# A change to a kernel

A Trainium2 kernel in Tile. Each change is traced through the code before it is run; then its result is given, and at the end why.

## The inputs

From the reference program:

~~~python
kernel_name = 'mk_conv_attn_hybrid_d4_conv_nhwc96_4543e3'
~~~

The reference program's inputs, by name, type and shape:

~~~text
x: float32 [4, 64, 64, 96]
L0_conv_in_proj_w: float32 [384, 96]
L0_conv_conv_w: float32 [192, 1, 3, 3]
L0_conv_conv_b: float32 [192]
L0_conv_x_proj_w: float32 [4, 38, 192]
L0_conv_dt_w: float32 [4, 192, 6]
L0_conv_dt_b: float32 [4, 192]
L0_conv_A_logs: float32 [768, 16]
L0_conv_Ds: float32 [768]
L0_conv_ln_w: float32 [192]
L0_conv_ln_b: float32 [192]
L0_conv_out_proj_w: float32 [96, 192]
L1_conv_in_proj_w: float32 [384, 96]
L1_conv_conv_w: float32 [192, 1, 3, 3]
L1_conv_conv_b: float32 [192]
L1_conv_x_proj_weight: float32 [4, 38, 192]
L1_conv_dt_projs_weight: float32 [4, 192, 6]
L1_conv_dt_projs_bias: float32 [4, 192]
L1_conv_A_logs: float32 [768, 16]
L1_conv_Ds: float32 [768]
L1_conv_ln_gamma: float32 [192]
L1_conv_ln_beta: float32 [192]
L1_conv_out_proj_w: float32 [96, 192]
L2_attn_Wqkv: float32 [96, 288]
L2_attn_bqkv: float32 [288]
L2_attn_Wff: float32 [96, 96]
L2_attn_bff: float32 [96]
L2_ffn_W1: float32 [384, 96]
L2_ffn_b1: float32 [384]
L2_ffn_W2: float32 [96, 384]
L2_ffn_b2: float32 [96]
L3_attn_Wqkv: float32 [96, 288]
L3_attn_bqkv: float32 [288]
L3_attn_Wff: float32 [96, 96]
L3_attn_bff: float32 [96]
L3_ffn_W1: float32 [384, 96]
L3_ffn_b1: float32 [384]
L3_ffn_W2: float32 [96, 384]
L3_ffn_b2: float32 [96]
~~~

## The kernel

This version passes the check below. Parts that the changes do not touch are left out, as marked.

~~~python
from contextlib import ExitStack
import concourse.bass as bass
import concourse.tile as tile
from concourse import mybir
from concourse.masks import make_identity
from concourse._compat import with_exitstack
F32 = mybir.dt.float32
F16 = mybir.dt.float16
BF16 = mybir.dt.bfloat16
F8 = mybir.dt.float8e5
AF = mybir.ActivationFunctionType
ALU = mybir.AluOpType
C = 96
D = 192
N = 16
R = 6
K = 4
HW = 64
L = HW * HW
T = 512
NT = L // T
TB = 1024
NTB = L // TB
J = 3
NG = 2
GN = N // NG
MANUAL = {mybir.EngineType.PE, mybir.EngineType.DVE, mybir.EngineType.Activation, mybir.EngineType.Pool}
POOL_N = (1, 4, 7, 10, 13)
@with_exitstack
def kernel_body(ctx: ExitStack, tc: tile.TileContext, ins, out, layers=(0, 1, 2, 3)):
    nc = tc.nc
    NB = out.shape[0]
    wp = ctx.enter_context(tc.tile_pool(name="wp", bufs=1))
    sp = ctx.enter_context(tc.tile_pool(name="sp", bufs=1))
    ps = ctx.enter_context(tc.tile_pool(name="ps", bufs=1, space=bass.MemoryType.PSUM))
    dr = ctx.enter_context(tc.tile_pool(name="dr", bufs=1, space=bass.MemoryType.DRAM))
    def st(shape, dtype, tag, bufs, name=None):
        return sp.tile(shape, dtype, tag=tag, name=name or tag, bufs=bufs)
    def psB():
        return ps.tile([128, TB], F32, tag="psB", name="psB", bufs=2)
    def psY():
        return ps.tile([128, TB], F32, tag="psY", name="psY", bufs=1)
    def psM(shape):
        return ps.tile(shape, F32, tag="psM", name="psM", bufs=2)
    def rep(shape, name):
        return st(shape, F32, "rep", 11, name)
    def flow(shape, name, dtype=F32):
        return st(shape, dtype, "flow", 6, name)
    def part(shape, name):
        return st(shape, F32, "part", 4, name)
    def wide(shape, name):
        return st(shape, F32, "wide", 4, name)
    def thin(shape, name):
        return st(shape, F32, "thin", 3, name)
    def small(shape, name, dtype=F32):
        return st(shape, dtype, name, 2, name)
    ident = wp.tile([128, 128], F32, tag="ident", name="ident")
    make_identity(nc, ident)
    mhalf = wp.tile([128, 32], F32, tag="mhalf", name="mhalf")
    nc.vector.memset(mhalf, -0.5)
    gmat = wp.tile([C, C], F32, tag="gmat", name="gmat")
    nc.sync.dma_start(gmat, ins["c_gmat"])
    hmask = wp.tile([C, C], F32, tag="hmask", name="hmask")
    nc.sync.dma_start(hmask, ins["c_hmask"])
# ... lines 65 to 68 left out
    sel = wp.tile([96, N, 128], BF16, tag="sel", name="sel")
# ... lines 70 to 75 left out
    ident8 = wp.tile([128, 128], F8, tag="ident8", name="ident8")
    nc.vector.tensor_copy(ident8, ident, saturate=False)
    fold = wp.tile([128, 64], F32, tag="fold", name="fold")
    nc.vector.tensor_add(fold, ident[:, 0:64], ident[:, 64:128])
    minus = wp.tile([96, 2 * N], BF16, tag="minus", name="minus")
    nc.vector.tensor_scalar_mul(minus, m32[0:96], -1.0)
    def per_channel(name, cols, src, tag):
        t = wp.tile([128, J, cols], F32, tag=tag, name=tag)
        for i in range(2):
            nc.sync.dma_start(t[64 * i : 64 * i + 64], src.rearrange("(j c) k -> c j k", c=64))
        return t
    def scan_weights(li):
        p = f"L{li}_"
        a = wp.tile([128, K, J, N // 2], F32, tag=p + "a", name=p + "a")
        for h in range(2):
            for k in range(K):
                for j in range(J):
                    nc.sync.dma_start(
                        a[64 * h : 64 * h + 64, k, j],
                        ins[p + "alog"][k].rearrange("(j c) (q h) -> h j c q", c=64, h=2)[h, j],
                    )
        nc.scalar.activation(a, a, AF.Exp)
        nc.vector.tensor_scalar_mul(a, a, -1.0)
        return {"a": a, "dtb": per_channel("dtb", K, ins[p + "dtb"], p + "dtb")}
    W = {li: scan_weights(li) for li in layers if li < 2}
    def conv_weights(li):
        p = f"L{li}_"
        w = {"cb": per_channel("cb", 1, ins[p + "cb"], p + "cb")}
        wf = w["wf"] = st([C, 9, D], F32, "wf", 1)
        nc.sync.dma_start(wf, ins[p + "cw"].partition_broadcast(C))
        wx = thin([C, D], "wx")
        nc.sync.dma_start(wx, ins[p + "win"][:, 0:D])
        nc.vector.tensor_mul(wf, wf, wx.unsqueeze(1).broadcast_to([C, 9, D]))
        wz = w["wz"] = st([C, D], F32, "wz", 1)
        nc.sync.dma_start(wz, ins[p + "win"][:, D:])
        return w
    def tail_weights(li):
        p = f"L{li}_"
        lnw, lnb, ds = (per_channel(n, m, ins[p + n], p + n) for n, m in (("lnw", 1), ("lnb", 1), ("ds", K)))
        ow = st([128, J, C], F32, "w1", 1, "ow")
        dsum = small([128, J, 1], "dsum")
        dg = st([128, J, 128], F32, "dg", 1)
        for i in range(2):
            nc.sync.dma_start(ow[64 * i : 64 * i + 64], ins[p + "ow"].rearrange("(j c) o -> c j o", c=64))
        nc.vector.reduce_sum(dsum, ds, axis=mybir.AxisListType.X)
        for j in range(J):
            nc.vector.tensor_scalar_mul(dg[:, j, :], ident, dsum[:, j, :])
        return {"ow": ow, "lnw": lnw, "lnb": lnb, "dg": dg}
    def mlp_weights():
        at = [li for li in layers if li >= 2]
        n = max(len(at), 1)
        w1 = st([C, n, 4 * C], F8, "wz", 1, "w1q")
        b1f = st([128, n, 3], F32, "b1f", 1)
        held = st([128, n * (6 * C + 1) + n * 3 * C // 4], F32, "wf", 1, "pj")
        pj = held[:, 0 : n * (6 * C + 1)].rearrange("p (n c) -> p n c", n=n)
        w2 = held[:, n * (6 * C + 1) :].bitcast(F8).rearrange("p (n m c) -> p n m c", n=n, m=3)
        def quantized(q, src, shape):
            t = wide(shape, "wq")
            nc.sync.dma_start(t, src)
            yield False
            yield False
            nc.vector.tensor_copy(q, t, saturate=False)
        for a, li in enumerate(at):
            p = f"L{li}_"
            nc.sync.dma_start(pj[0:C, a, 0 : 2 * C], ins[p + "wqkv"][:, C:])
            nc.sync.dma_start(pj[C : C + 1, a, 0 : 2 * C], ins[p + "bqkv"][:, C:])
            nc.sync.dma_start(pj[0 : C + 1, a, 2 * C : 3 * C + 1], ins[p + "wqt"])
            nc.sync.dma_start(pj[0:C, a, 3 * C + 1 : 4 * C + 1], ins[p + "wff"])
            nc.sync.dma_start(pj[C : C + 1, a, 4 * C + 1 : 5 * C + 1], ins[p + "bff"])
            yield from quantized(w1[:, a], ins[p + "w1"], [C, 4 * C])
            yield from quantized(w2[:, a], ins[p + "w2"].rearrange("(m p) c -> p m c", p=128), [128, 3, C])
            b1 = small([128, 3], "b1q", F8)
            yield from quantized(b1, ins[p + "b1"], [128, 3])
            nc.vector.tensor_copy(b1f[:, a], b1)
            b2 = small([128, C], "b2q", F8)
            yield from quantized(b2, ins[p + "b2"].partition_broadcast(128), [128, C])
            nc.vector.tensor_copy(pj[:, a, 5 * C + 1 :], b2)
            W[li] = {"pj": pj[0 : C + 1, a], "w1": w1[:, a], "w2": w2[:, a], "b1f": b1f[:, a],
                     "b2f": pj[:, a, 5 * C + 1 :]}
    MORE = 2
    eps = wp.tile([128, 1], F32, tag="eps", name="eps")
    nc.vector.memset(eps, 1e-5)
    def conv_pieces(w, xin, xc, zg, done):
        norms = []
        for i in range(2):
            stats = small([C, NT, 6], "gst")
            for t in range(NT):
                xb = thin([C, T], "xb")
                nc.sync.dma_start(xb, xin[i][:, t * T : (t + 1) * T])
                if t:
                    yield False
                nc.vector.bn_stats(stats[:, t, :], xb)
            mv = small([C, 2], "gmv")
            nc.vector.bn_aggr(mv, stats)
            yield False
# ... lines 171 to 188 left out
            shift = small([C, 1], f"gshift{i}")
            nc.vector.scalar_tensor_tensor(shift, mean, -1.0, scale, ALU.mult, ALU.mult)
            norms.append((scale, shift))
        rows = T // HW
        def load(t):
            pads = []
            for i in range(2):
                r0, r1 = t * rows - 1, (t + 1) * rows + 1
                lo, hi = max(r0, 0), min(r1, HW)
                pad = wide([C, rows + 2, HW + 2], "pad")
                nc.vector.memset(pad[:, :, 0:1], 0.0)
                nc.vector.memset(pad[:, :, HW + 1 : HW + 2], 0.0)
                if lo > r0:
                    nc.vector.memset(pad[:, 0, 1 : HW + 1], 0.0)
                if hi < r1:
                    nc.vector.memset(pad[:, rows + 1, 1 : HW + 1], 0.0)
                inner = pad[:, lo - r0 : hi - r0, 1 : HW + 1]
                nc.sync.dma_start(inner, xin[i][:, lo * HW : hi * HW].rearrange("p (r c) -> p r c", c=HW))
                pads.append((pad, inner))
            return pads
        coming = load(0)
# ... lines 210 to 239 left out
                if j == J - 1:
                    done[0] += 1
                yield False
    def tail_pieces(w, units, y, xc, zg, xin, xout, tokens, wide=wide, thin=thin, psM=psM):
        U = 256
        for t in units:
            while t * U >= flushed(y):
                yield False
            tt = slice(t * U, (t + 1) * U)
            yu, xu, yt, zu = (wide([128, J, U], n) for n in ("yu", "xu", "yt", "zu"))
            yt = yt.rearrange("p j (q c) -> p (j q c)", q=2).rearrange("p (q i j c) -> p q i j c", q=2, i=2, j=J)
            yn = yu.rearrange("p j c -> p (j c)").rearrange("p (q j i c) -> p q j i c", q=2, j=J, i=2)
            nc.sync.dma_start(yu, y[:, :, tt])
            nc.sync.dma_start(xu, xc[:, :, tt])
            nc.sync.dma_start(zu, zg[:, :, tt])
            xr = st([C, 2, U], F32, "xr", 1)
            for i in range(2):
                nc.sync.dma_start(xr[:, i, :], xin[i][:, tt])
            yield False
            yield False
            tot, nmean, dev = (small([128, 4], n) for n in ("ytot", "ynm", "ydev"))
            def statistics(q, pt):
                for i in range(2):
                    c = slice(2 * q + i, 2 * q + i + 1)
                    nc.scalar.activation(
                        yt[:, q, i], pt[:, i].rearrange("p (j c) -> p j c", j=J), AF.Copy, accum_out=tot[:, c]
                    )
                c = slice(2 * q, 2 * q + 2)
                nc.scalar.activation(nmean[:, c], tot[:, c], AF.Copy, scale=-1.0 / D)
                for i in range(2):
                    c = slice(2 * q + i, 2 * q + i + 1)
                    nc.scalar.activation(
                        pt[:, i], pt[:, i], AF.Square, bias=nmean[:, c], accum_out=dev[:, c]
                    )
            for q in range(2):
                tok = slice(q * 128, (q + 1) * 128)
                pt = psM([128, 2, D])
                for j in range(J):
                    o = pt[:, :, 64 * j : 64 * j + 64]
                    nc.tensor.matmul(o, yu[:, j, tok], ident, start=True, stop=False)
                    nc.tensor.matmul(o, xu[:, j, tok], w["dg"][:, j, :], start=False, stop=True)
                if q:
                    statistics(0, pts)
                pts = pt
# ... lines 284 to 292 left out
            yield False
            def normalize(q):
                for i in range(2):
                    c = 2 * q + i
                    nc.scalar.activation(
                        yn[:, q, :, i, :], yt[:, q, i], AF.Identity, bias=nb[:, c : c + 1], scale=rstd[:, c : c + 1]
                    )
            normalize(0)
            yield False
            for q in range(2):
                tok = slice(q * 128, (q + 1) * 128)
                at = slice(t * U + q * 128, t * U + (q + 1) * 128)
                pn = psM([128, J, 128])
                for j in range(J):
                    nc.tensor.transpose(pn[:, j, :], yn[:, q, j].rearrange("p i c -> p (i c)"), ident)
                yield True
                for j in range(J):
                    nc.scalar.activation(
                        pn[:, j, :], pn[:, j, :], AF.Identity, bias=w["lnb"][:, j, :], scale=w["lnw"][:, j, :]
                    )
                yield True
                yield True
                gt = thin([128, J, 128], "gt")
                nc.vector.tensor_mul(gt, pn, zu[:, :, tok])
                if q == 0:
                    normalize(1)
                yield True
                xo = thin([128, 2, C] if tokens else [C, 2, 128], "xn")
                pos = [None, None]
                for i in range(2):
                    half = slice(64 * i, 64 * i + 64)
                    po = pos[i] = psM([128, C] if tokens else [C, 128])
                    if tokens:
                        nc.tensor.matmul(po, xr[:, i, tok], ident[0:C, 0:C], start=True, stop=False)
                    else:
                        nc.tensor.matmul(po, ident[0:C, 0:C], xr[:, i, tok], start=True, stop=False)
                    for j in range(J):
                        g, o = gt[half, j, :], w["ow"][half, j, :]
                        g, o = (g, o) if tokens else (o, g)
                        nc.tensor.matmul(po, g, o, start=False, stop=(j == J - 1))
                yield True
                for i in range(2):
                    nc.scalar.copy(xo[:, i, :], pos[i])
                    nc.sync.dma_start(xout[i][at] if tokens else xout[i][:, at], xo[:, i, :])
            if tokens:
                ready[0] = t + 1
    def pieces(li, k, t):
        if li == 0:
            if k in (0, 2):
                tt = t if k == 0 else NTB - 1 - t
                img = lambda v: v[:, tt * TB : (tt + 1) * TB]
                view = lambda v: v if k == 0 else v[:, ::-1]
                return img, [(view, lambda o: o)], lambda py, v: [
                    (py[:, s * T : (s + 1) * T], view(v)[:, s * T : (s + 1) * T]) for s in range(2)
                ]
            cols = TB // HW
            tt = t if k == 1 else NTB - 1 - t
            img = lambda v: v.rearrange("p (h w) -> p h w", w=HW)[:, :, tt * cols : (tt + 1) * cols]
            def view(v):
                v = v.rearrange("p h w -> p w h")
                return v if k == 1 else v[:, ::-1, ::-1]
            return img, [(view, lambda o: o.rearrange("p (w h) -> p w h", h=HW))], lambda py, v: [
                (py[:, s * T : (s + 1) * T], view(v)[:, s * cols // 2 : (s + 1) * cols // 2]) for s in range(2)
            ]
        img = lambda v: v[:, t * TB : (t + 1) * TB]
        if k == 0:
            return img, [(lambda v: v, lambda o: o)], None
        s = 1 << k
        n = TB // (s * HW)
        def by_row(r):
            return (
                lambda v: v.rearrange("p (a i b j) -> p i a b j", i=s, j=s, b=HW // s)[:, r],
                lambda o: o.rearrange("p (a b i j) -> p i a b j", i=s, j=s, b=HW // s)[:, r],
            )
        def by_band(a):
            return (
                lambda v: v.rearrange("p (a i b j) -> p a b i j", i=s, j=s, b=HW // s)[:, a],
                lambda o: o.rearrange("p (a b i j) -> p a b i j", i=s, j=s, b=HW // s)[:, a],
            )
        def resumed(py, v):
            v = v.rearrange("p (a i b j) -> p a b i j", i=s, j=s, b=HW // s)
            return [(py[:, a * TB // n : (a + 1) * TB // n], v[:, a]) for a in range(n)]
        return img, [by_row(r) for r in range(s)] if s < n else [by_band(a) for a in range(n)], resumed
    def imaged(li, k, v):
        return v.rearrange("p (h w) -> p h w", h=HW) if li == 0 and k in (1, 3) else v
    def prepare(ph, k, t):
        li = phases[ph][0]
        img, views, resumed = pieces(li, k, t)
# ... lines 381 to 383 left out
        raws, pps, rests, pds = [], [], [], []
        taken = {}
        def weights():
            if t == 0:
                xp = st([128, J, 76], F32, "xp", 1)
                nc.sync.dma_start(xp, ins[f"L{li}_xp"][k])
                dtw = st([76, J, 128], F32, "dtw", 1)
                nc.sync.dma_start(dtw[64:76], ins[f"L{li}_dtw"][k])
                order[0] = (xp, dtw)
        def load(j):
            if k == 0:
                xs.append(st([128, TB], F32, "xs", 3))
                nc.sync.dma_start(xs[j], img(xcd[ph][:, j, :]))
                return
            r = imaged(li, k, st([128, TB], F32, "delta", 3, "xraw"))
            nc.sync.dma_start(r, img(xcd[ph][:, j, :]))
            raws.append(r)
        def permute(j):
            xs.append(st([128, TB], F32, "xs", 3))
            for src, dst in views:
                nc.scalar.copy(dst(xs[j]), src(raws[j]))
        def project(s, j):
            if j == 0:
                pps.append(psM([76, T]))
            nc.tensor.matmul(
                pps[s], order[0][0][:, j, :], xs[j][:, halves[s]], start=(j == 0), stop=(j == J - 1)
            )
        def rows(s):
            if s == 0:
                p["parts"] = st([96, TB], BF16, "spB", 2)
                p["bc"] = dr.tile([4 * N, TB], F32, tag="bc", name="bc", bufs=2)
# ... lines 415 to 417 left out
        def cut(s, q):
            of = taken.pop(s) if q else pps[s][0 : 2 * N]
            nc.scalar.copy(p["parts"][32 * q : 32 * q + 32, halves[s]], of)
        def take(s, q):
            of = taken[s] = psM([2 * N, T])
            part = slice(0, 32 * q + 32)
            nc.tensor.matmul(of, ident[0 : 2 * N, 0 : 2 * N], rests[s][0 : 2 * N], start=True, stop=False)
            nc.tensor.matmul(of, minus[part], p["parts"][part, halves[s]], start=False, stop=True)
        def steps(s, j):
            pds.append(psM([128, T]))
            nc.tensor.matmul(
                pds[-1], order[0][1][64:76, j, :], rests[s][64:76], start=True, stop=True
            )
        def biased(s, j):
            if s == 0:
                deltas.append(st([128, TB], F32, "delta", 3))
            nc.scalar.activation(
                deltas[j][:, halves[s]], pds[J * s + j], AF.Identity, bias=W[li]["dtb"][:, j, k : k + 1]
            )
        def softplus():
            for j in range(J):
                nc.scalar.activation(deltas[j], deltas[j], AF.Softplus)
        def inputs(j):
            nc.gpsimd.tensor_mul(xs[j], deltas[j], xs[j])
        def twice(key, j, i, h):
            if i == 0 and h == 0:
                p[key][j] = [st([128, TB], F32, "dup", 12, key[:-1]) for _ in range(2)]
            of = (deltas if key == "deltas" else xs)[j]
            nc.sync.dma_start(p[key][j][i][64 * h : 64 * h + 64], of[64 * i : 64 * i + 64])
        plan = {}
        def at(place, what, *arg):
            plan.setdefault(place, []).append((what, *arg))
# ... lines 450 to 483 left out
    def spread(task):
        _, at, v, n = task
        r = reps[at, v, n] = rep([128, TB], "crep" if v else "brep")
        row = 2 * N * v + N * (n % 2) + n - n % 2
        for h in range(2):
            nc.sync.dma_start(r[64 * h : 64 * h + 64], made[at]["bc"][row + h].partition_broadcast(64))
    def begin(i):
        at, g, j, n = tiles[i]
# ... lines 492 to 499 left out
        at, g, j, n = tiles[i]
# ... lines 501 to 506 left out
    def decays(i, out):
        at, g, j, n = tiles[i]
        ph, k, t = blocks[at]
        nc.scalar.activation(
            out, made[at]["deltas"][j][n % 2], AF.Exp, scale=W[phases[ph][0]]["a"][:, k, j, n // 2 : n // 2 + 1]
        )
    def product(i):
        at, g, j, n = tiles[i]
        if n not in POOL_N:
            nc.vector.tensor_mul(scanned[i][0], scanned[i][0], made[at]["dus"][j][n % 2])
    def scan(i):
        at, g, j, n = tiles[i]
# ... lines 519 to 529 left out
    def weigh(i):
        at, g, j, n = tiles[i]
        f = scanned[i][1]
        nc.gpsimd.tensor_mul(f[:, 0:TB], f[:, 1:], reps[at, 1, n])
    def recall(i):
        at, g, j, n = tiles[i]
        ph, k, t = blocks[at]
        if k:
            sums[at, j] = imaged(phases[ph][0], k, part([128, TB], "yold"))
            nc.sync.dma_start(sums[at, j], made[at]["img"](yd[ph][:, j, :]))
    def resume(i):
        at, g, j, n = tiles[i]
        py = sums[at, g, j] = psY()
        if g == 0 and blocks[at][1] == 0:
            return
        old = sums.pop((at, j))
        if g == 0:
            parts = made[at]["resumed"](py, old)
        else:
            parts = [(py[:, s * T : (s + 1) * T], old[:, s * T : (s + 1) * T]) for s in range(2)]
        banks = len(parts) * T // TB
        for m, (o, v) in enumerate(parts):
            nc.tensor.matmul(o, ident, v, start=(m % banks == 0), stop=False)
    def gather(i):
        at, g, j, n = tiles[i]
        py = sums[at, g, j]
        two = [scanned.pop(e)[1] for e in (i - 1, i)]
        fresh = g == 0 and blocks[at][1] == 0 and n == 1
        for s in range(2):
            ss = slice(s * T, (s + 1) * T)
            for e in range(2):
                nc.tensor.matmul(
                    py[64 * e : 64 * e + 64, ss], fold, two[e][:, ss],
                    start=fresh, stop=(n == g * GN + GN - 1),
                )
    def flush(i):
        at, g, j, n = tiles[i]
        ph, k, t = blocks[at]
        py = sums.pop((at, g, j))
        if g < NG - 1:
            sums[at, j] = part([128, TB], "ysum")
            nc.scalar.copy(sums[at, j], py)
            return
        yb = imaged(phases[ph][0], k, part([128, TB], "ynew"))
        for src, dst in made[at]["views"]:
            nc.scalar.copy(src(yb), dst(py))
        nc.sync.dma_start(made[at]["img"](yd[ph][:, j, :]), yb)
    Q = TB // 128
    class Step:
        def __init__(self, engine, us, take=(), give=(), wait=(), mark=None, forks=()):
            self.engine, self.us, self.take, self.give = engine, us, take, give
            self.wait, self.mark, self.forks = wait, mark, forks
    def run(threads, pools):
# ... lines 583 to 596 left out
        while state:
# ... lines 598 to 601 left out
                pools[tag].remove(got[-1])
                s[4][tag] = got[-1]
            got = [slot[1] for slot in got]
            s[0] = at + step.us + 0.15
            if step.engine:
                busy[step.engine] = at + step.us
            for tag in step.give:
# ... lines 609 to 614 left out
            except StopIteration:
                state.remove(s)
    def normed(xt, ones):
        held = yield Step("DVE", 3.1, take=("stats",))
        ts = held[:, 0 : 6 * Q].rearrange("p (q h s) -> p q h s", h=2, s=3)
        for q in range(Q):
            nc.vector.bn_stats(ts[:, q].rearrange("p h s -> p (h s)"), xt[:, q, :])
        dif, tot, dev, rs, rstd, nb = (held[:, m * Q : m * Q + Q] for m in range(6, 12))
        nc.vector.tensor_sub(dif, ts[:, :, 0, 1], ts[:, :, 1, 1])
        nc.vector.tensor_add(tot, ts[:, :, 0, 1], ts[:, :, 1, 1])
        nc.vector.tensor_add(dev, ts[:, :, 0, 2], ts[:, :, 1, 2])
        nc.vector.scalar_tensor_tensor(dif, dif, C / 4, dif, ALU.mult, ALU.mult)
        nc.vector.tensor_add(dev, dev, dif)
        nc.vector.tensor_scalar(rs, dev, 1.0 / C, 1e-5, ALU.mult, ALU.add)
        yield Step("POOL", 1.9)
        nc.gpsimd.tensor_tensor(rstd, rs, mhalf[:, 0:Q], ALU.pow)
        nc.gpsimd.tensor_mul(tot, tot, rstd)
        to = yield Step("ACT", 3.9, take=("tn",) if ones else ("quants",))
        tn = to if ones else to[:, 3, 0 : Q * C].rearrange("p (q c) -> p q c", c=C)
        if ones:
            nc.gpsimd.memset(tn[:, :, C : C + 1], 1.0)
        nc.scalar.activation(nb, tot, AF.Copy, scale=-0.5)
        for q in range(Q):
            nc.scalar.activation(
                tn[:, q, 0:C], xt[:, q, :], AF.Identity, bias=nb[:, q : q + 1], scale=rstd[:, q : q + 1],
                **({} if ones else {"saturate": False})
            )
        pn = yield Step("PE", 2.9 if ones else 1.2, take=("psB",), give=("stats",))
        pn = pn[0 : C + ones]
        for q in range(Q):
            nc.tensor.matmul(
                pn[:, q * 128 : (q + 1) * 128], tn[:, q, :], ident if ones else ident8, start=True, stop=True
            )
        return to, pn
    def gram(b, li, t, xt, pg):
        tn, pn = yield from normed(xt, 1)
        tT = yield Step("ACT", 1.0, take=("tT",), give=("psB",))
        nc.scalar.copy(tT, pn)
        yield Step("PE", 2.2, take=("G",), give=("tn",))
        for q in range(Q):
            nc.tensor.matmul(pg, tn[:, q, :], tn[:, q, :], start=(q == 0), stop=(q == Q - 1))
        yield Step("DVE", 0.3, give=("G",), mark=("gram", b, li, t))
        if (b, li) not in begun:
# ... lines 658 to 663 left out
        for li in ends:
# ... lines 665 to 667 left out
            def product(rows, lhsT, rhs):
                nc.tensor.matmul(pg[0:rows, 0:C], lhsT, rhs, start=True, stop=True)
                return pg[0:rows, 0:C]
# ... lines 671 to 688 left out
    def attended(b, li, xt, tT):
        tag, n = ("psB", Q) if b < NB - 2 else ("psM", Q // 2)
        yield Step(None, 0.0, wait=(("mm", b, li),))
        for a in range(0, Q, n):
            po = yield Step("PE", 0.28 * n, take=(tag,), give=("tT",) if a + n == Q else ())
            po = (po if n == Q else late(po)).rearrange("p (q c) -> p q c", c=128)
            for q in range(n):
                o = (a + q) * 128
                nc.tensor.matmul(po[:, q, 0:C], tT[:, o : o + 128], mixed[b], start=True, stop=True)
            yield Step("DVE", 1.0 if n == Q else 0.6, give=(tag,))
            nc.vector.tensor_add(xt[:, a : a + n, :], po[:, :, 0:C], xt[:, a : a + n, :])
    def feed_forward(key, w, xt):
        quants, pn = yield from normed(xt, 0)
        yield Step("DVE", 1.25, give=("psB",))
        tq, hq = quants[0:C, 0], quants[:, 1:]
        nc.vector.tensor_copy(tq, pn, saturate=False)
        def hidden(m):
            ph = yield Step("PE", 0.7, take=("psB",))
            for h in range(2):
                hh = slice(h * T, (h + 1) * T)
                nc.tensor.matmul(ph[:, hh], w["w1"][:, m * 128 : (m + 1) * 128], tq[:, hh], start=True, stop=True)
            h16 = yield Step("ACT", 1.0, take=("h16",), give=("psB",))
            nc.scalar.copy(h16, ph)
            yield Step("POOL", 1.2)
            nc.gpsimd.tensor_scalar(h16, h16, w["b1f"][:, m : m + 1], 0.0, ALU.add, ALU.max)
            yield Step("DVE", 0.75, give=("h16",), mark=("hq", *key, m))
            nc.vector.tensor_copy(hq[:, m, :], h16, saturate=False)
        def outer(h):
            tag = "O" if key[0] < NB - 2 else "psM"
            pz = yield Step("PE", 1.3, take=(tag,))
            pz = (pz if tag == "O" else late(pz)).rearrange("p (q c) -> p q c", c=128)
            for q in range(4):
                a = 4 * h + q
                for m in range(3):
                    nc.tensor.matmul(
                        pz[:, q, 0:C], hq[:, m, a * 128 : (a + 1) * 128], w["w2"][:, m, :],
                        start=(m == 0), stop=(m == 2),
                    )
            o16 = yield Step("ACT", 0.5, take=("o16",), give=(tag,), mark=("o", *key, h))
            nc.scalar.copy(o16, pz[:, :, 0:C])
            yield Step("POOL", 0.95)
            nc.gpsimd.tensor_add(o16, o16, w["b2f"].unsqueeze(1).broadcast_to([128, 4, C]))
            yield Step("DVE", 0.6, give=("o16",), mark=("x", *key, h))
            xb = xt[:, 4 * h : 4 * h + 4, :]
            nc.vector.tensor_add(xb, o16, xb)
        yield Step(None, 0.0, forks=[hidden(m) for m in range(3)])
        yield Step(None, 0.0, wait=[("hq", *key, m) for m in range(3)], forks=[outer(h) for h in range(2)])
        yield Step(None, 0.0, give=("quants",), wait=[("o", *key, h) for h in range(2)])
        yield Step(None, 0.0, wait=[("x", *key, h) for h in range(2)])
    def quarter(b, t, pg):
        fresh = [("tail", 4 * t + 3)] if b >= NB - 2 else []
        xt = yield Step(None, 4.0, take=("xt",), wait=fresh)
        nc.sync.dma_start(xt, xtd[b][t * TB : (t + 1) * TB].rearrange("(a p) c -> p a c", p=128))
        for m, li in enumerate(ends):
# ... lines 743 to 748 left out
        yield Step(None, 3.0, give=("xt",))
        nc.sync.dma_start(out[b, t * TB : (t + 1) * TB].rearrange("(a p) c -> p a c", p=128), xt)
    def late(m, banks={}):
        if m not in banks:
            banks[m] = psM([128, T])
        return banks[m]
# ... lines 755 to 757 left out
    pairs = NB // 2
    last = max(li for li in layers if li < 2)
    phases = [(li, pair) for li in (0, 1) if li in layers for pair in range(pairs)]
    xcd, zgd, yd = (
        [dr.tile([128, J, L], F32, tag=f"{n}{ph}", name=f"{n}{ph}") for ph in range(len(phases))]
        for n in ("xcd", "zgd", "yd")
    )
    xd = {(li, b): dr.tile([C, L], F32, tag=f"xd{li}{b}", name=f"xd{li}{b}") for li in (0, 1) for b in range(NB)}
    xtd = [dr.tile([L, C], F32, tag=f"xtd{b}", name=f"xtd{b}") for b in range(NB)]
    xof = {b: ins["x"][b] for b in range(NB)}
    xins = []
    for li, pair in phases:
        two = (2 * pair, 2 * pair + 1)
        xins.append([xof[b] for b in two])
        xof.update({b: xd[li, b] for b in two})
    done, ready = [[0] for _ in phases], [0]
    cw, tw = {}, {}
    def conv(ph):
        li = phases[ph][0]
        if li not in cw:
            cw[li] = conv_weights(li)
        yield from conv_pieces(cw[li], xins[ph], xcd[ph], zgd[ph], done[ph])
    def flushed(y):
        return L if y is not yd[-1] else max(0, (now[0] - 8) // per - (len(blocks) - NTB)) * TB
    def tail(ph, units=range(L // 256), **slots):
        li, pair = phases[ph]
        if li not in tw:
            tw[li] = tail_weights(li)
        yield from tail_pieces(
            tw[li], units, yd[ph], xcd[ph], zgd[ph], xins[ph],
            [xtd[2 * pair + i] if li == last else xd[li, 2 * pair + i] for i in range(2)], li == last, **slots
        )
    def behind(ph):
        if ph == 0:
            yield from convs[0]
        if ph + 1 < len(phases) and ph == 0:
            yield from conv(1)
        if ph > 0:
            yield from tail(ph - 1)
            if ph + 1 < len(phases):
                yield from conv(ph + 1)
        if ph + 1 == len(phases):
            yield from mlp_weights()
            yield from tail(ph, range(rest))
    blocks = [(ph, k, t) for ph in range(len(phases)) for k in range(K) for t in range(NTB)]
    tiles = [(at, g, j, n) for at in range(len(blocks)) for g in range(NG) for j in range(J)
             for n in range(g * GN, (g + 1) * GN)]
    per = NG * J * GN
    made, reps, sums, states, scanned, order = {}, {}, {}, {}, {}, [None]
    end = len(tiles)
    now, rest = [0], (L - TB) // 256
    with tc.manual_schedule(engines=MANUAL):
        convs = [conv(0)]
        while done[0][0] < TB // T:
            next(convs[0])
        made[0], plan, kept = prepare(*blocks[0])
        for place in sorted(plan):
            for what, *arg in plan[place]:
                what(*arg)
        aside, holds, todo = None, False, {}
        def advance():
            nonlocal aside, holds
            holds = next(aside, None) if aside is not None else None
            if holds is None:
                aside = None
# ... lines 823 to 885 left out
        bank = psY()
        pg = bank[0 : C + 1, 0 : C + 1]
        def several(n, shape, dtype, tag, bufs, name):
            return [st(shape, dtype, tag, bufs, name) for _ in range(n)]
# ... lines 890 to 913 left out
    for li, (xp, dtw, dtb, lnw, lnb) in names.items():
# ... lines 915 to 921 left out
        both = np.zeros((K, 128, J, 76), np.float32)
        back = np.zeros((K, 12, J, 128), np.float32)
# ... lines 924 to 936 left out
    for li in (2, 3):
# ... lines 938 to 954 left out
def build(a, layers=(0, 1, 2, 3)):
# ... lines 956 to 959 left out
    aps = {
        k: nc.dram_tensor(f"in_{k}", v.shape, mybir.dt.from_np(v.dtype), kind="ExternalInput").ap()
        for k, v in a.items()
    }
    out = nc.dram_tensor("out_0", (a["x"].shape[0], L, C), F32, kind="ExternalOutput").ap()
    with tile.TileContext(nc) as tc:
        kernel_body(tc, aps, out, layers=layers)
    return nc, arrays
def kernel(**inputs):
    from concourse.bass_utils import run_bass_kernel_spmd as run
    a = lay_out(inputs)
    nc, arrays = build(a)
    r = run(nc, [arrays], core_ids=[0])
    return r.results[0]["out_0"].reshape(a["x"].shape[0], HW, HW, C)
~~~

## The check

Each version is built for the chip and then run in the instruction-level simulator with its race detector on. The run must end, and the outputs must be finite and agree with the reference within bounds. A version can fail by a data race, a semaphore race, a deadlock, NaN or inf, wrong values, a read of memory that it has not written, or a refusal by the build. The simulator fills memory that was never written with NaN and refuses most reads of bytes that still belong to an earlier tile. Tile gives a tile its slot at its first write; tiles of one tag take their slots in the order in which the code first writes them, while other ready work may be reordered; a deadlock over slots is found when the kernel is built.

## Change 1, to the kernel above

~~~diff
--- before.py
+++ after.py
@@ -58,6 +58,8 @@
     make_identity(nc, ident)
     mhalf = wp.tile([128, 32], F32, tag="mhalf", name="mhalf")
     nc.vector.memset(mhalf, -0.5)
+    fourth = wp.tile([128, 8], F32, tag="fourth", name="fourth")
+    nc.vector.memset(fourth, 0.25)
     gmat = wp.tile([C, C], F32, tag="gmat", name="gmat")
     nc.sync.dma_start(gmat, ins["c_gmat"])
     hmask = wp.tile([C, C], F32, tag="hmask", name="hmask")
@@ -96,31 +98,33 @@
                     )
         nc.scalar.activation(a, a, AF.Exp)
         nc.vector.tensor_scalar_mul(a, a, -1.0)
-        return {"a": a, "dtb": per_channel("dtb", K, ins[p + "dtb"], p + "dtb")}
-    W = {li: scan_weights(li) for li in layers if li < 2}
+        return {"a": a, "dtb": per_channel("dtb", K, ins[p + "dtb"], p + "dtb"),
+                "ds": per_channel("ds", K, ins[p + "ds"], p + "ds")}
+    W = {}
     def conv_weights(li):
         p = f"L{li}_"
         w = {"cb": per_channel("cb", 1, ins[p + "cb"], p + "cb")}
         wf = w["wf"] = st([C, 9, D], F32, "wf", 1)
         nc.sync.dma_start(wf, ins[p + "cw"].partition_broadcast(C))
-        wx = thin([C, D], "wx")
+        wx = st([C, D], F32, "wx", 1)
         nc.sync.dma_start(wx, ins[p + "win"][:, 0:D])
-        nc.vector.tensor_mul(wf, wf, wx.unsqueeze(1).broadcast_to([C, 9, D]))
         wz = w["wz"] = st([C, D], F32, "wz", 1)
         nc.sync.dma_start(wz, ins[p + "win"][:, D:])
+        w["join"] = lambda: nc.vector.tensor_mul(wf, wf, wx.unsqueeze(1).broadcast_to([C, 9, D]))
         return w
+    def skips(li):
+        dsum = small([128, J, 1], "dsum")
+        nc.vector.reduce_sum(dsum, W[li]["ds"], axis=mybir.AxisListType.X)
+        dg = W[li]["dg"] = st([128, J, 128], F32, "dg", 1)
+        for j in range(J):
+            nc.scalar.activation(dg[:, j, :], ident, AF.Copy, scale=dsum[:, j, :])
     def tail_weights(li):
         p = f"L{li}_"
-        lnw, lnb, ds = (per_channel(n, m, ins[p + n], p + n) for n, m in (("lnw", 1), ("lnb", 1), ("ds", K)))
+        lnw, lnb = (per_channel(n, 1, ins[p + n], p + n) for n in ("lnw", "lnb"))
         ow = st([128, J, C], F32, "w1", 1, "ow")
-        dsum = small([128, J, 1], "dsum")
-        dg = st([128, J, 128], F32, "dg", 1)
         for i in range(2):
             nc.sync.dma_start(ow[64 * i : 64 * i + 64], ins[p + "ow"].rearrange("(j c) o -> c j o", c=64))
-        nc.vector.reduce_sum(dsum, ds, axis=mybir.AxisListType.X)
-        for j in range(J):
-            nc.vector.tensor_scalar_mul(dg[:, j, :], ident, dsum[:, j, :])
-        return {"ow": ow, "lnw": lnw, "lnb": lnb, "dg": dg}
+        return {"ow": ow, "lnw": lnw, "lnb": lnb}
     def mlp_weights():
         at = [li for li in layers if li >= 2]
         n = max(len(at), 1)
@@ -157,14 +161,21 @@
     nc.vector.memset(eps, 1e-5)
     def conv_pieces(w, xin, xc, zg, done):
         norms = []
+        def part_of(n):
+            xb = wide([C, T], "xb")
+            nc.sync.dma_start(xb, xin[n // NT][:, n % NT * T : (n % NT + 1) * T])
+            return xb
+        xbs = [part_of(n) for n in range(3)]
+        yield False
+        yield False
         for i in range(2):
             stats = small([C, NT, 6], "gst")
             for t in range(NT):
-                xb = thin([C, T], "xb")
-                nc.sync.dma_start(xb, xin[i][:, t * T : (t + 1) * T])
                 if t:
                     yield False
-                nc.vector.bn_stats(stats[:, t, :], xb)
+                nc.vector.bn_stats(stats[:, t, :], xbs.pop(0))
+                if i * NT + t + 3 < 2 * NT:
+                    xbs.append(part_of(i * NT + t + 3))
             mv = small([C, 2], "gmv")
             nc.vector.bn_aggr(mv, stats)
             yield False
@@ -189,6 +200,8 @@
             shift = small([C, 1], f"gshift{i}")
             nc.vector.scalar_tensor_tensor(shift, mean, -1.0, scale, ALU.mult, ALU.mult)
             norms.append((scale, shift))
+        if "join" in w:
+            w.pop("join")()
         rows = T // HW
         def load(t):
             pads = []
@@ -240,23 +253,30 @@
                 if j == J - 1:
                     done[0] += 1
                 yield False
-    def tail_pieces(w, units, y, xc, zg, xin, xout, tokens, wide=wide, thin=thin, psM=psM):
+    def tail_pieces(w, units, y, zg, xin, xout, tokens):
         U = 256
+        def load(t):
+            tt = slice(t * U, (t + 1) * U)
+            yu, zu = (wide([128, J, U], n) for n in ("yu", "zu"))
+            nc.sync.dma_start(yu, y[:, :, tt])
+            nc.sync.dma_start(zu, zg[:, :, tt])
+            return yu, zu
+        coming = None
         for t in units:
-            while t * U >= flushed(y):
+            tt = slice(t * U, (t + 1) * U)
+            if coming is None:
+                while t * U >= flushed(y):
+                    yield False
+                coming = load(t)
                 yield False
-            tt = slice(t * U, (t + 1) * U)
-            yu, xu, yt, zu = (wide([128, J, U], n) for n in ("yu", "xu", "yt", "zu"))
+                yield False
+            (yu, zu), coming = coming, None
+            yt = wide([128, J, U], "yt")
             yt = yt.rearrange("p j (q c) -> p (j q c)", q=2).rearrange("p (q i j c) -> p q i j c", q=2, i=2, j=J)
             yn = yu.rearrange("p j c -> p (j c)").rearrange("p (q j i c) -> p q j i c", q=2, j=J, i=2)
-            nc.sync.dma_start(yu, y[:, :, tt])
-            nc.sync.dma_start(xu, xc[:, :, tt])
-            nc.sync.dma_start(zu, zg[:, :, tt])
             xr = st([C, 2, U], F32, "xr", 1)
             for i in range(2):
                 nc.sync.dma_start(xr[:, i, :], xin[i][:, tt])
-            yield False
-            yield False
             tot, nmean, dev = (small([128, 4], n) for n in ("ytot", "ynm", "ydev"))
             def statistics(q, pt):
                 for i in range(2):
@@ -272,12 +292,11 @@
                         pt[:, i], pt[:, i], AF.Square, bias=nmean[:, c], accum_out=dev[:, c]
                     )
             for q in range(2):
-                tok = slice(q * 128, (q + 1) * 128)
                 pt = psM([128, 2, D])
                 for j in range(J):
-                    o = pt[:, :, 64 * j : 64 * j + 64]
-                    nc.tensor.matmul(o, yu[:, j, tok], ident, start=True, stop=False)
-                    nc.tensor.matmul(o, xu[:, j, tok], w["dg"][:, j, :], start=False, stop=True)
+                    nc.tensor.matmul(
+                        pt[:, :, 64 * j : 64 * j + 64], yu[:, j, q * 128 : (q + 1) * 128], ident, start=True, stop=True
+                    )
                 if q:
                     statistics(0, pts)
                 pts = pt
@@ -297,45 +316,66 @@
                     nc.scalar.activation(
                         yn[:, q, :, i, :], yt[:, q, i], AF.Identity, bias=nb[:, c : c + 1], scale=rstd[:, c : c + 1]
                     )
-            normalize(0)
-            yield False
-            for q in range(2):
-                tok = slice(q * 128, (q + 1) * 128)
-                at = slice(t * U + q * 128, t * U + (q + 1) * 128)
+            def back(q):
                 pn = psM([128, J, 128])
                 for j in range(J):
                     nc.tensor.transpose(pn[:, j, :], yn[:, q, j].rearrange("p i c -> p (i c)"), ident)
-                yield True
+                return pn
+            def scaled(pn):
                 for j in range(J):
                     nc.scalar.activation(
                         pn[:, j, :], pn[:, j, :], AF.Identity, bias=w["lnb"][:, j, :], scale=w["lnw"][:, j, :]
                     )
-                yield True
-                yield True
-                gt = thin([128, J, 128], "gt")
-                nc.vector.tensor_mul(gt, pn, zu[:, :, tok])
-                if q == 0:
-                    normalize(1)
-                yield True
-                xo = thin([128, 2, C] if tokens else [C, 2, 128], "xn")
-                pos = [None, None]
+            def gate(q, pn):
+                g = zu[:, :, q * 128 : (q + 1) * 128]
+                nc.vector.tensor_mul(g, pn, g)
+            normalize(0)
+            yield False
+            pn0 = back(0)
+            normalize(1)
+            yield True
+            scaled(pn0)
+            pn1 = back(1)
+            yield True
+            scaled(pn1)
+            yield True
+            gate(0, pn0)
+            n = units.index(t) + 1
+            if n < len(units) and units[n] * U < flushed(y):
+                coming = load(units[n])
+            yield True
+            gate(1, pn1)
+            yield True
+            if tokens:
+                po = psM([128, 2, 2, 128])
+                xo = thin([128, 2, 2, C], "xn")
                 for i in range(2):
                     half = slice(64 * i, 64 * i + 64)
-                    po = pos[i] = psM([128, C] if tokens else [C, 128])
-                    if tokens:
-                        nc.tensor.matmul(po, xr[:, i, tok], ident[0:C, 0:C], start=True, stop=False)
-                    else:
-                        nc.tensor.matmul(po, ident[0:C, 0:C], xr[:, i, tok], start=True, stop=False)
+                    for q in range(2):
+                        tok = slice(q * 128, (q + 1) * 128)
+                        o = po[:, i, q, 0:C]
+                        nc.tensor.matmul(o, xr[:, i, tok], ident[0:C, 0:C], start=True, stop=False)
+                        for j in range(J):
+                            nc.tensor.matmul(o, zu[half, j, tok], w["ow"][half, j, :], start=False, stop=(j == J - 1))
+                    yield True
+                nc.scalar.copy(xo, po[:, :, :, 0:C])
+                for i in range(2):
+                    nc.sync.dma_start(xout[i][tt].rearrange("(q p) c -> p q c", p=128), xo[:, i])
+                ready[0] = t + 1
+            else:
+                xo = thin([C, 2, U], "xn")
+                pos = []
+                for i in range(2):
+                    half = slice(64 * i, 64 * i + 64)
+                    pos.append(psM([C, U]))
+                    nc.tensor.matmul(pos[i], ident[0:C, 0:C], xr[:, i, :], start=True, stop=False)
                     for j in range(J):
-                        g, o = gt[half, j, :], w["ow"][half, j, :]
-                        g, o = (g, o) if tokens else (o, g)
-                        nc.tensor.matmul(po, g, o, start=False, stop=(j == J - 1))
-                yield True
+                        nc.tensor.matmul(pos[i], w["ow"][half, j, :], zu[half, j, :], start=False, stop=(j == J - 1))
+                    yield True
                 for i in range(2):
                     nc.scalar.copy(xo[:, i, :], pos[i])
-                    nc.sync.dma_start(xout[i][at] if tokens else xout[i][:, at], xo[:, i, :])
-            if tokens:
-                ready[0] = t + 1
+                    nc.sync.dma_start(xout[i][:, tt], xo[:, i, :])
+            yield False
     def pieces(li, k, t):
         if li == 0:
             if k in (0, 2):
@@ -384,6 +424,10 @@
         raws, pps, rests, pds = [], [], [], []
         taken = {}
         def weights():
+            if li not in W:
+                W[li] = scan_weights(li)
+            if t == 0 and k == 0 and "dg" not in W[li]:
+                skips(li)
             if t == 0:
                 xp = st([128, J, 76], F32, "xp", 1)
                 nc.sync.dma_start(xp, ins[f"L{li}_xp"][k])
@@ -534,33 +578,31 @@
     def recall(i):
         at, g, j, n = tiles[i]
         ph, k, t = blocks[at]
-        if k:
-            sums[at, j] = imaged(phases[ph][0], k, part([128, TB], "yold"))
-            nc.sync.dma_start(sums[at, j], made[at]["img"](yd[ph][:, j, :]))
+        sums[at, j] = imaged(phases[ph][0], k, part([128, TB], "yold"))
+        nc.sync.dma_start(sums[at, j], made[at]["img"]((yd if k else xcd)[ph][:, j, :]))
     def resume(i):
         at, g, j, n = tiles[i]
+        ph, k, t = blocks[at]
         py = sums[at, g, j] = psY()
-        if g == 0 and blocks[at][1] == 0:
-            return
         old = sums.pop((at, j))
-        if g == 0:
+        of = W[phases[ph][0]]["dg"][:, j, :] if g == 0 and k == 0 else ident
+        if g == 0 and k:
             parts = made[at]["resumed"](py, old)
         else:
             parts = [(py[:, s * T : (s + 1) * T], old[:, s * T : (s + 1) * T]) for s in range(2)]
         banks = len(parts) * T // TB
         for m, (o, v) in enumerate(parts):
-            nc.tensor.matmul(o, ident, v, start=(m % banks == 0), stop=False)
+            nc.tensor.matmul(o, of, v, start=(m % banks == 0), stop=False)
     def gather(i):
         at, g, j, n = tiles[i]
         py = sums[at, g, j]
         two = [scanned.pop(e)[1] for e in (i - 1, i)]
-        fresh = g == 0 and blocks[at][1] == 0 and n == 1
         for s in range(2):
             ss = slice(s * T, (s + 1) * T)
             for e in range(2):
                 nc.tensor.matmul(
                     py[64 * e : 64 * e + 64, ss], fold, two[e][:, ss],
-                    start=fresh, stop=(n == g * GN + GN - 1),
+                    start=False, stop=(n == g * GN + GN - 1),
                 )
     def flush(i):
         at, g, j, n = tiles[i]
@@ -602,7 +644,7 @@
                 pools[tag].remove(got[-1])
                 s[4][tag] = got[-1]
             got = [slot[1] for slot in got]
-            s[0] = at + step.us + 0.15
+            s[0] = at + step.us + (0.4 if step.engine == "PE" else 0.15)
             if step.engine:
                 busy[step.engine] = at + step.us
             for tag in step.give:
@@ -615,18 +657,19 @@
             except StopIteration:
                 state.remove(s)
     def normed(xt, ones):
-        held = yield Step("DVE", 3.1, take=("stats",))
+        held = yield Step("DVE", 2.0, take=("stats",))
         ts = held[:, 0 : 6 * Q].rearrange("p (q h s) -> p q h s", h=2, s=3)
         for q in range(Q):
             nc.vector.bn_stats(ts[:, q].rearrange("p h s -> p (h s)"), xt[:, q, :])
+        yield Step("POOL", 3.4)
         dif, tot, dev, rs, rstd, nb = (held[:, m * Q : m * Q + Q] for m in range(6, 12))
-        nc.vector.tensor_sub(dif, ts[:, :, 0, 1], ts[:, :, 1, 1])
-        nc.vector.tensor_add(tot, ts[:, :, 0, 1], ts[:, :, 1, 1])
-        nc.vector.tensor_add(dev, ts[:, :, 0, 2], ts[:, :, 1, 2])
-        nc.vector.scalar_tensor_tensor(dif, dif, C / 4, dif, ALU.mult, ALU.mult)
-        nc.vector.tensor_add(dev, dev, dif)
-        nc.vector.tensor_scalar(rs, dev, 1.0 / C, 1e-5, ALU.mult, ALU.add)
-        yield Step("POOL", 1.9)
+        nc.gpsimd.tensor_sub(dif, ts[:, :, 0, 1], ts[:, :, 1, 1])
+        nc.gpsimd.tensor_add(tot, ts[:, :, 0, 1], ts[:, :, 1, 1])
+        nc.gpsimd.tensor_add(dev, ts[:, :, 0, 2], ts[:, :, 1, 2])
+        nc.gpsimd.tensor_mul(dif, dif, dif)
+        nc.gpsimd.tensor_scalar(dev, dev, 1.0 / C, 1e-5, ALU.mult, ALU.add)
+        nc.gpsimd.tensor_mul(dif, dif, fourth[:, 0:Q])
+        nc.gpsimd.tensor_add(rs, dev, dif)
         nc.gpsimd.tensor_tensor(rstd, rs, mhalf[:, 0:Q], ALU.pow)
         nc.gpsimd.tensor_mul(tot, tot, rstd)
         to = yield Step("ACT", 3.9, take=("tn",) if ones else ("quants",))
@@ -639,7 +682,7 @@
                 tn[:, q, 0:C], xt[:, q, :], AF.Identity, bias=nb[:, q : q + 1], scale=rstd[:, q : q + 1],
                 **({} if ones else {"saturate": False})
             )
-        pn = yield Step("PE", 2.9 if ones else 1.2, take=("psB",), give=("stats",))
+        pn = yield Step("PE", 1.5 if ones else 1.0, take=("psB",), give=("stats",))
         pn = pn[0 : C + ones]
         for q in range(Q):
             nc.tensor.matmul(
@@ -650,7 +693,7 @@
         tn, pn = yield from normed(xt, 1)
         tT = yield Step("ACT", 1.0, take=("tT",), give=("psB",))
         nc.scalar.copy(tT, pn)
-        yield Step("PE", 2.2, take=("G",), give=("tn",))
+        yield Step("PE", 1.1, take=("G",), give=("tn",))
         for q in range(Q):
             nc.tensor.matmul(pg, tn[:, q, :], tn[:, q, :], start=(q == 0), stop=(q == Q - 1))
         yield Step("DVE", 0.3, give=("G",), mark=("gram", b, li, t))
@@ -690,12 +733,12 @@
         tag, n = ("psB", Q) if b < NB - 2 else ("psM", Q // 2)
         yield Step(None, 0.0, wait=(("mm", b, li),))
         for a in range(0, Q, n):
-            po = yield Step("PE", 0.28 * n, take=(tag,), give=("tT",) if a + n == Q else ())
+            po = yield Step("PE", 0.18 * n, take=(tag,), give=("tT",) if a + n == Q else ())
             po = (po if n == Q else late(po)).rearrange("p (q c) -> p q c", c=128)
             for q in range(n):
                 o = (a + q) * 128
                 nc.tensor.matmul(po[:, q, 0:C], tT[:, o : o + 128], mixed[b], start=True, stop=True)
-            yield Step("DVE", 1.0 if n == Q else 0.6, give=(tag,))
+            yield Step("DVE", 1.0 if n == Q else 0.65, give=(tag,))
             nc.vector.tensor_add(xt[:, a : a + n, :], po[:, :, 0:C], xt[:, a : a + n, :])
     def feed_forward(key, w, xt):
         quants, pn = yield from normed(xt, 0)
@@ -709,13 +752,13 @@
                 nc.tensor.matmul(ph[:, hh], w["w1"][:, m * 128 : (m + 1) * 128], tq[:, hh], start=True, stop=True)
             h16 = yield Step("ACT", 1.0, take=("h16",), give=("psB",))
             nc.scalar.copy(h16, ph)
-            yield Step("POOL", 1.2)
-            nc.gpsimd.tensor_scalar(h16, h16, w["b1f"][:, m : m + 1], 0.0, ALU.add, ALU.max)
-            yield Step("DVE", 0.75, give=("h16",), mark=("hq", *key, m))
+            yield Step("DVE", 0.6)
+            nc.vector.tensor_scalar(h16, h16, w["b1f"][:, m : m + 1], 0.0, ALU.add, ALU.max)
+            yield Step("DVE", 0.9, give=("h16",), mark=("hq", *key, m))
             nc.vector.tensor_copy(hq[:, m, :], h16, saturate=False)
         def outer(h):
             tag = "O" if key[0] < NB - 2 else "psM"
-            pz = yield Step("PE", 1.3, take=(tag,))
+            pz = yield Step("PE", 1.0, take=(tag,))
             pz = (pz if tag == "O" else late(pz)).rearrange("p (q c) -> p q c", c=128)
             for q in range(4):
                 a = 4 * h + q
@@ -728,9 +771,9 @@
             nc.scalar.copy(o16, pz[:, :, 0:C])
             yield Step("POOL", 0.95)
             nc.gpsimd.tensor_add(o16, o16, w["b2f"].unsqueeze(1).broadcast_to([128, 4, C]))
-            yield Step("DVE", 0.6, give=("o16",), mark=("x", *key, h))
+            yield Step("POOL", 0.95, give=("o16",), mark=("x", *key, h))
             xb = xt[:, 4 * h : 4 * h + 4, :]
-            nc.vector.tensor_add(xb, o16, xb)
+            nc.gpsimd.tensor_add(xb, o16, xb)
         yield Step(None, 0.0, forks=[hidden(m) for m in range(3)])
         yield Step(None, 0.0, wait=[("hq", *key, m) for m in range(3)], forks=[outer(h) for h in range(2)])
         yield Step(None, 0.0, give=("quants",), wait=[("o", *key, h) for h in range(2)])
@@ -779,13 +822,13 @@
         yield from conv_pieces(cw[li], xins[ph], xcd[ph], zgd[ph], done[ph])
     def flushed(y):
         return L if y is not yd[-1] else max(0, (now[0] - 8) // per - (len(blocks) - NTB)) * TB
-    def tail(ph, units=range(L // 256), **slots):
+    def tail(ph, units=range(L // 256)):
         li, pair = phases[ph]
         if li not in tw:
             tw[li] = tail_weights(li)
         yield from tail_pieces(
-            tw[li], units, yd[ph], xcd[ph], zgd[ph], xins[ph],
-            [xtd[2 * pair + i] if li == last else xd[li, 2 * pair + i] for i in range(2)], li == last, **slots
+            tw[li], units, yd[ph], zgd[ph], xins[ph],
+            [xtd[2 * pair + i] if li == last else xd[li, 2 * pair + i] for i in range(2)], li == last
         )
     def behind(ph):
         if ph == 0:
@@ -811,6 +854,8 @@
         while done[0][0] < TB // T:
             next(convs[0])
         made[0], plan, kept = prepare(*blocks[0])
+        if len(phases) > pairs:
+            W[phases[-1][0]] = scan_weights(phases[-1][0])
         for place in sorted(plan):
             for what, *arg in plan[place]:
                 what(*arg)
~~~

### Trace

1. Hunks in order.
- `fourth` [128,8] F32 is added, memset to 0.25.
- `scan_weights` also loads `ds`; `W` starts empty.
- `conv_weights`: `wx` gets its own tag; the `wf` multiply becomes `join`.
- `skips(li)` builds `dg` on ScalarE; `tail_weights` loses `ds` and `dg`.
- `conv_pieces`: `xb` moves to tag "wide" (4 slots), prefetched three deep; `join` runs after the norms.
- `tail_pieces`: `xu` goes, `yu` and `zu` are prefetched, the gate is written into `zu`; the token path uses one `po = psM([128, 2, 2, 128])`.
- `weights()` calls `scan_weights` and `skips` lazily.
- `recall` loads `xcd` at k=0; `resume` seeds psY through `dg`; `gather` has `start=False`.
- `run` timings; `normed` statistics move to GpSimd; `feed_forward` swaps engines.
- `tail` drops `xc` and `slots`; the last layer's `scan_weights` is called before the first plan.

2. `normed` arithmetic. Old: rs = (dev + (C/4)·dif²)/C + 1e-5. New: dev/C + 1e-5 + 0.25·dif². These are equal. Q = 1024/128 = 8 matches `fourth`. All operands are SBUF, legal for GpSimd, and each instruction keeps the same partitions as its neighbour. `h16` on VectorE and `o16`, `xb` on GpSimd are SBUF tiles. The new `Step` values alter the order that `run` computes, and so the order in which the steps are issued.

3. Skip term. Old tail: y + xc·dsum, through `dg`. New: at g=0, k=0 `resume` issues `matmul(o, dg[:, j, :], v, start=(m % banks == 0))`, where `dg` is diagonal, giving dsum[p]·xc[p]. With 2 parts, banks = 2·512/1024 = 1, so both matmuls start, one per bank, over all 128 partitions. `gather` with `start=False` then adds onto set bits. At k=0 `img` is the plain slice t·TB for both layers and `view` is the identity, so `if g == 0 and k` rightly avoids the `None` `resumed` of layer 1. The term enters `yd` once. The lines calling `recall` (823 to 885) are left out.

4. Is `dg` written before it is read? `weights()` runs `skips` when `t == 0 and k == 0 and "dg" not in W[li]`, during preparation of the layer's first block. Tag "dg" has one slot. Layer 1's `dg` is written while preparing its first block, during layer 0's last block with k=3. The last reader of layer 0's `dg` is at k=0 of that phase, long issued, so the slot is free. The early `W[phases[-1][0]] = scan_weights(...)` stands once, before the plan, and `if li not in W` prevents a second load under the same tags.

5. `xb` slots. Three `part_of` loads take three of four "wide" slots. Trip i=0, t=0: `bn_stats` reads xb0, then part 3 loads into the fourth slot. Trip i=1, t=0 reads part 8 and loads 11. The last load is at i·8+t+3 = 15, that is i=1, t=4; t=5..7 drain the list. All 16 parts are read in order. `behind` runs conv and tail one after the other, so neither holds "wide" tiles of the other. `join` stands before `load(0)`; the matmuls reading `wf` are left out, after it.

6. Tail slots. Unit t holds `yu`, `zu`, `yt`. `yt` is last read in `normalize(1)` and `yu` (as `yn`) in `back(1)`, both issued before `coming = load(units[n])`. The two new tiles take the fourth slot and a freed one; `zu` stays. The next `yt` finds the other freed slot. psM has two slots: `pn0` and `pn1` are both live, released by `gate(0)` and `gate(1)`, which are issued before `po` or `pos` are first written. `pn0` needs a `pt` slot, whose readers are the statistics, issued earlier. No slot cycle shows in the printed lines. `gate` has one PSUM input and writes the `zu` half that the output matmuls then read.

7. Non-token path. `pos[i] = psM([C, 256])` is 1 KiB per partition, one tile per i. Each holds a 96-row identity matmul, then three with `ow[half]`, `zu[half]`. Different i go to different live tiles, hence different banks; within a tile the layout equals the old one with N=256.

8. Token path, banks. `po` is 2·2·128·4 = 2048 bytes per partition: exactly one bank. Four groups (i,q) lie at columns 0, 128, 256, 384, each writing 96 columns on 128 partitions. Does a later `start=True` spoil a group? The Trainium skill, "PSUM — Partial Sum Buffer", states that a first matmul clears the bank's bits and not its data. Each group ends with `stop=(j == J - 1)` before the next starts, so the sums survive, and the copy reads only `0:C`.

9. Token path, row tiles. For i=0 the matmuls `zu[half, j, tok]`, `ow[half, j, :]` use partitions 0..63; for i=1 they use 64..127. The old code had `po = pos[i] = psM(...)`, a bank per i. Now both row tiles write one bank, all four quadrants. The same skill page states that different row tiles may not access one bank at the same time, that software must synchronise them, and that such writes raise the collision error. The TensorE sequence is: (i=0,q=0) rows 0..95, then three on rows 0..63; the same for q=1; `yield True`; (i=1,q=0) rows 0..95, then three on rows 64..127. Does anything order the last rows-0..63 write before the first rows-64..127 write? In this path's own lines, between them stand only the yield, which itself emits no wait, and the 96-row matmul with `xr[:, 1, tok]`. Tile gives two TensorE instructions queue order only. The operands `zu[64:128]` were written by `gate(0)` and `gate(1)`, which the i=0 matmuls already waited for, so they bring no new semaphore between the halves.

10. Could the 96-row matmul close it? It overlaps the rows of both halves, and the Trainium skill, "TensorE: Matmul & The Clock Gate", states that matmuls start and end in program order. The old code also followed a 96-row matmul by a rows-64..127 matmul in one bank. That makes neighbours overlapping in rows safe in practice, but in-order ending is not a wait for the earlier write to finish before a later one starts. The pair of disjoint row tiles in one bank is new, and no printed line synchronises it. Whether the intervening matmul counts as separation, the Trainium skill does not say.

11. Weighing. Steps 2 to 8 close on printed lines; growth in SBUF is small (`wx` 768 bytes, `fourth` 32, `ds` 96 per partition), and the total cannot be formed. Slot cycles through the left-out schedule remain possible but unshown. The one open fault is step 9: rows 0..63 and rows 64..127 writing the single bank of `po` with queue order alone, met at the first token tail unit of the last scan layer. The forecast is a data race in the form of a PSUM bank conflict, with a real chance that the 96-row matmul separates the halves and the version passes.

Verdict before the run: it fails with a data race (chance of passing: 42 in 100).

### Result

The version failed with a data race.

~~~text
PsumBankConflict: PSUM bank conflict (core 0): PE WRITE(psM_39955) and the earlier PE WRITE(psM_39955) both use PSUM bank 0, partitions 0-31, and nothing orders them: the earlier instruction is PE instruction #15476 and engine PE is only synchronized with PE instructions through #15452. PSUM collision: two Tensor Engine matmuls from different row tiles (stationary operands at SBUF partitions 0 and 64, tiling mode 64x128) write the same PSUM bank quadrant (partitions 0-127 and 0-127) without ordering. The PE array runs different row tiles of one tiling mode concurrently; on trn2 this is NRT error 1004 (PSUM_COLLISION) at 4 or more fp32 columns per matmul and silently wrong sums at 1-2 columns.
Prior Instruction I-39964 :  PE Matmult out=[dt.float32@psM_39955_set+128:[[512, 128], [1, 96]]] in=[dt.float32@ow_39736_set+192:[[288, 64], [1, 96]], dt.float32@zu_39740_set+640:[[768, 64], [1, 128]]] start_tensor_calc=False stop_tensor_calc=True tile_size=(64, 128) tile_position=(0, 0) 
Current Instruction I-39966 :  PE Matmult out=[dt.float32@psM_39955_set+256:[[512, 128], [1, 96]]] in=[dt.float32@ow_39736_set+18432:[[288, 64], [1, 96]], dt.float32@zu_39740_set+49152:[[768, 64], [1, 128]]] start_tensor_calc=False stop_tensor_calc=False tile_size=(64, 128) tile_position=(64, 0) 
~~~

## Trying a fix

Step 9 found this: `psM_39955` is `po`; I-39964 is the last write with i=0, q=1 at tile_position (0, 0), and I-39966 the first `zu[half, j, tok]` write with i=1 at (64, 0). Each i needs its own bank, as `pos[i]` has without tokens.

~~~diff
--- before.py
+++ after.py
@@ -348,17 +348,18 @@
             yield True
             if tokens:
-                po = psM([128, 2, 2, 128])
+                pos = []
                 xo = thin([128, 2, 2, C], "xn")
                 for i in range(2):
                     half = slice(64 * i, 64 * i + 64)
+                    pos.append(psM([128, 2, 128]))
                     for q in range(2):
                         tok = slice(q * 128, (q + 1) * 128)
-                        o = po[:, i, q, 0:C]
+                        o = pos[i][:, q, 0:C]
                         nc.tensor.matmul(o, xr[:, i, tok], ident[0:C, 0:C], start=True, stop=False)
                         for j in range(J):
                             nc.tensor.matmul(o, zu[half, j, tok], w["ow"][half, j, :], start=False, stop=(j == J - 1))
                     yield True
-                nc.scalar.copy(xo, po[:, :, :, 0:C])
                 for i in range(2):
+                    nc.scalar.copy(xo[:, i], pos[i][:, :, 0:C])
                     nc.sync.dma_start(xout[i][tt].rearrange("(q p) c -> p q c", p=128), xo[:, i])
                 ready[0] = t + 1
~~~

Rows 0-63 and rows 64-127 now write different live tiles, hence different banks. Two psM slots are held where one was, but `pn0` and `pn1` held two just before and are released by the gates, and the branch without tokens already holds two across the same yields. Each tile takes 1 KiB of its padded bank, so PSUM does not grow. What remains is a fault in the left-out schedule that the first one hid. Chance of passing: 85 in 100.

The patched version passed the check.

The run confirms that two tiles close the conflict and that no slot cycle or second fault shows in the build or the simulator; the patched version was not run on a chip. The patch cures the fault: the halves write separate live banks. It gives up the single `po` tile and the single copy into `xo`, and holds two psM slots. The branch without tokens already has `pos.append(psM([C, U]))`, so no other printed place needs mending.

## Why change 1 failed

The deciding rule is in the message and on the PSUM page that step 8 names: different row tiles of one tiling mode may not write one bank and quadrant at the same time, and software must synchronise them. Before the change, `po = pos[i] = psM(...)` gave each half its own tile.

The page reports error 1004 on trn2 for such writes at four or more fp32 columns; these write 96. Whether this pair overlaps on a chip across the 96-row matmul was not run.

The trace in hindsight. Steps 8 and 9 decided it: `po` fills one bank, and step 9 names the pair of row tiles that the message reports. Step 11 miscounts: `ds` is no growth of 96 bytes, since the old `tail_weights` already loaded it at the same size under the same tag, `p + "ds"`. The result settles the doubt of step 10 for the checker: the 96-row matmul between the halves does not count as ordering. The slot cycles left open in steps 6 and 11 did not arise, since the patched version passed and differs only in the token path. Step 11 also says that steps 2 to 8 close on printed lines, but steps 3, 4 and 5 rested in part on left-out lines: the callers of `recall`, the place of `weights` in the plan and the matmuls reading `wf`. The remark in step 10 that overlapping neighbours are "safe in practice" rested on a simulator pass alone.

To carry over. When a change merges per-half PSUM tiles into one tile, check whether matmuls of different row tiles of one tiling mode (operands that start at partitions 0 and 64, for example) now write the same bank and quadrant with nothing that orders them. A matmul of another tile size standing between them is not a wait.
